# A change to a kernel

A Trainium2 kernel in raw Bass. Each change is traced through the code before it is run; then its result is given, and at the end why.

## The inputs

From the reference program:

~~~python
kernel_name = 'mk_gps_d2_gnn_r32_f13a30'
~~~

The reference program's inputs, by name, type and shape:

~~~text
x: float32 [3125, 256]
src: int32 [50000]
dst: int32 [50000]
edge_weight: float32 [50000]
L0_gnn_weight: float32 [256, 256]
L0_mix_W_qk: float32 [2, 256, 256]
L0_mix_b_qk: float32 [2, 256]
L0_mix_W_v: float32 [256, 256]
L0_mix_b_v: float32 [256]
L0_mix_gamma: float32 [256]
L0_mix_beta: float32 [256]
L0_ffn_router_w: float32 [32, 256]
L0_ffn_router_b: float32 [32]
L0_ffn_W1: float32 [32, 256, 64]
L0_ffn_b1: float32 [32, 64]
L0_ffn_W2: float32 [32, 64, 256]
L0_ffn_b2: float32 [32, 256]
L1_gnn_W_in: float32 [256, 256]
L1_gnn_b_in: float32 [256]
L1_gnn_W_agg: float32 [3, 256, 256]
L1_gnn_W_self: float32 [3, 256, 256]
L1_gnn_b_hid: float32 [3, 256]
L1_gnn_W_out: float32 [256, 256]
L1_gnn_b_out: float32 [256]
L1_mix_W_qkv: float32 [256, 768]
L1_mix_b_qkv: float32 [768]
L1_mix_W_out: float32 [256, 256]
L1_mix_b_out: float32 [256]
L1_ffn_Wr: float32 [256, 8]
L1_ffn_br: float32 [8]
L1_ffn_W1: float32 [8, 256, 512]
L1_ffn_b1: float32 [8, 512]
L1_ffn_W2: float32 [8, 512, 256]
L1_ffn_b2: float32 [8, 256]
L1_ffn_gamma: float32 [256]
L1_ffn_beta: float32 [256]
~~~

## The kernel

This version passes the check below. Parts that the changes do not touch are left out, as marked.

~~~python
from contextlib import ExitStack
import concourse.bass as bass
from concourse import mybir
F32 = mybir.dt.float32
BF16 = mybir.dt.bfloat16
F32R = mybir.dt.float32r
F16 = mybir.dt.float16
I32 = mybir.dt.int32
U32 = mybir.dt.uint32
ALU = mybir.AluOpType
ACT = mybir.ActivationFunctionType
AX = mybir.AxisListType.X
P = 128
N, D, E = 3125, 256, 50000
KD = D // P
T = -(-N // P)
TAIL = N - (T - 1) * P
NP = T * P
EC = -(-E // P)
EREST = E - (EC - 1) * P
UB = 8
UN = -(-EC // UB)
# ... lines 23 to 29 stand in the diff
RING = 8
AW = D + 1
EX, H0 = 32, 64
FT = -(-((N + EX * (P - 1)) // P) // 8) * 8
# ... lines 34 to 38 left out
LN_ASK = (1, 3, 4)
ROWTOT, POSITIONS, TABLE, EXPERT_PARTS, HEAVY_TOTAL, HEAVY_IDS, HEAVY_ROWS, HEAVY_REST, HEAVY_SEL, CHOSEN = range(1, 11)
# ... lines 41 to 46 stand in the diff
CH = [(c * 512, min(512, N - c * 512)) for c in range(-(-N // 512))]
def gps_kernel(nc, x, src, dst, edge_weight, gnn0_W, mix0_Wqk, mix0_bqk, mix0_Wv, mix0_bv, mix0_gamma,
# ... lines 49 to 51 left out
    adj = nc.dram_tensor("adj", [TRASH + SPARE, 2], F32).ap()
    adj_c = nc.dram_tensor("adj_c", [TRASH, 1], F16).ap()
    xT_d = nc.dram_tensor("xT_d", [NP, D], F32).ap()
    xs_d = nc.dram_tensor("xs_d", [FT * P, D], F32).ap()
    ys_d = nc.dram_tensor("ys_d", [FT * P, D], F32).ap()
    with ExitStack() as ctx:
# ... lines 58 to 60 left out
        def sem(name):
            if name not in sems:
                sems[name] = ctx.enter_context(nc.semaphore(name))
            return sems[name]
        misc = sb("misc", [P, 1280])
        edgeF = sb("edgeF", [P, 3 * UB * UN])
        x_sb = sb("x_sb", [P, T, D])
        rows = sb("rows", [P, T, D])
# ... lines 69 to 72 left out
        accF = sb("accF", [P, 6564])
# ... lines 74 to 78 left out
        gF = sb("gF", [P, 2048])
# ... lines 80 to 88 left out
        rowid = sb("rowid", [P, 1])
# ... lines 90 to 95 left out
        banks = [ctx.enter_context(nc.psum_tensor(f"bank{i}", [P, 512], F32)) for i in range(4)]
# ... lines 97 to 114 left out
        Kc = edgeF[:, 0:UB * UN]
        sums = edgeF[:, UB * UN:3 * UB * UN].rearrange("p (u c) -> p u c", c=2)
        valsP = edgeF[:, UB * UN:3 * UB * UN].bitcast(BF16).rearrange("p (u c) -> p u c", c=4)
        z = edgeF[:, 0:2 * D].rearrange("p (s n) -> p s n", s=2)
        hb = edgeF[:, 2 * D:4 * D].rearrange("p (s k n) -> p s k n", s=2, k=KD)
        pairs = [b.rearrange("p (n c) -> p n c", c=2)
                 for b in (hT[:, :, :].rearrange("p k n -> p (k n)"), vals[:, :, :].rearrange("p t d -> p (t d)"))]
        cpack = accF[:, 0:NP].bitcast(F16).rearrange("p (s n) -> p s n", s=2)
        into_parts = accF[:, 5888:5888 + T * T].rearrange("p (k t) -> p k t", t=T)
# ... lines 124 to 131 stand in the diff
        level, wT, res1, res2 = eR[:, EW * 13:EW * 14], *(eR[:, EW * i:EW * (i + 1)] for i in range(7, 10))
        seen = xT[:, :, :].rearrange("p k n -> p (k n)").bitcast(BF16).rearrange("p (k n) -> p k n", n=256)
        below = wB[:, 1992:1992 + 2 * (T - 1)]
        most, most_i, second = cnt[0:2 * (T - 1), 0:1], cntI[0:2 * (T - 1), 0:1], off[0:2 * (T - 1), 0:1]
        landed = eidx[0:1, 16:16 + 2 * (T - 1)].rearrange("p (c k) -> p c k", k=T - 1)
        need = endt[0:1, 0:T - 1]
        cross = gF[:, :].bitcast(BF16).rearrange("p (s b n) -> p s b n", s=2, b=2)
# ... lines 139 to 143 left out
        def same_at(n, b, a, end):
            first = sum((UB - j) * P // 2 for j in range(b))
            if n % 2 == 0:
                home = accF[:, NP + first:NP + first + (UB - b) * P // 2]
            elif b < 5:
                home = wB[:, first:first + (UB - b) * P // 2]
            else:
# ... lines 151 to 158 stand in the diff
        WqT = wA[:, 2048:2560].rearrange("p (k n) -> p k n", k=KD)
        bn = wA[:, 2560:3072].rearrange("p (k n) -> p k n", k=KD)
# ... lines 161 to 163 left out
        f_x = accF[:, 0:1024].rearrange("p (s n) -> p s n", s=4)
# ... lines 165 to 218 left out
        def pt(ap):
            return ap.rearrange("(t p) d -> p t d", p=P)
        def kp(ap):
            return ap.rearrange("(k p) n -> p k n", p=P)
        def row(ap):
            return ap.rearrange("(a n) -> a n", a=1)
# ... lines 225 to 231 stand in the diff
            return m * (t - a) // (b - a)
        def turned_count(j):
            return 16 * ((T + XR - 1 - j % XR) // XR + j // XR + 1)
        def after_product(engine, l, d):
            if d % CB == CB - 1:
                engine.wait_ge(sem("chunk_done"), (CC - 1) * (l * T - 1) + d // CB + 1)
            else:
                engine.wait_ge(sem("walked"), 10 * (l - 1) + d // 2 + 1 - (d > 9) - (d > 19))
        @block.sync
        def _(sp):
# ... lines 242 to 262 stand in the diff
            sp.dma_start(Wk, kp(mix0_Wqk[1])).then_inc(w, 16)
            sp.dma_start(Wq, kp(mix0_Wqk[0])).then_inc(w, 16)
            sp.dma_start(colb[:, 0:2], mix0_bqk[1].rearrange("(k p) -> p k", p=P), allow_slow_non_contiguous=True).then_inc(w, 16)
            sp.dma_start(colb[:, 2:4], mix0_bqk[0].rearrange("(k p) -> p k", p=P), allow_slow_non_contiguous=True).then_inc(w, 16)
            sp.dma_start(colb[:, 4:6], mix0_gamma.rearrange("(k p) -> p k", p=P), allow_slow_non_contiguous=True).then_inc(w, 16)
            sp.dma_start(colb[:, 6:8], mix0_beta.rearrange("(k p) -> p k", p=P), allow_slow_non_contiguous=True).then_inc(w, 16)
# ... lines 269 to 278 stand in the diff
                    first, others = (sp.value_load(landed[0:1, i, k:k + 1], min_val=16, max_val=16 * ((EC + 2 - i) // 3)) for i in range(2))
                else:
                    first, others = (16 * ((EC + 2 - i) // 3) for i in range(2))
# ... lines 282 to 284 left out
            def load_pairs(k):
                if k >= 2:
# ... lines 287 to 294 stand in the diff
                s = k % T
                sp.dma_start(counts[:, k % 2, :], adj_c[s * PANEL:(s + 1) * PANEL, :].rearrange("(p n) a -> p (n a)", p=P))\
                    .then_inc(sem(f"panel{k % 2}"), 16)
            sp.wait_ge(sem("zeros_stored"), 16 * ZP)
            sp.wait_ge(sem("et_done"), T)
            sp.wait_ge(sem("lam_done"), T)
            sp.wait_ge(sem("written_by"), 1)
# ... lines 302 to 322 left out
            sp.dma_start(rowb[0:1, 768:1024], row(gnn1_bout)).then_inc(w, 16)
            sp.dma_start(rowb[0:1, 1024:1280], row(mix1_bout)).then_inc(w, 16)
            sp.dma_start(first_bias, gnn1_bhid[0].rearrange("(k p) -> p k", p=P), allow_slow_non_contiguous=True).then_inc(w, 16)
            sp.dma_start(hid_bias[:, 2:6], gnn1_bhid[1:3].rearrange("l (k p) -> p (l k)", p=P), allow_slow_non_contiguous=True).then_inc(w, 16)
            sp.dma_start(qk_bias[:, 0, :], row(mix1_bqkv[D:2 * D]).to_broadcast([P, D])).then_inc(w, 16)
            sp.dma_start(qk_bias[:, 1, :], row(mix1_bqkv[0:D]).to_broadcast([P, D])).then_inc(w, 16)
# ... lines 329 to 339 left out
            for s in range(4):
                sp.wait_ge(sem(f"f_stored{s}"), 16 * FT // 4)
# ... lines 342 to 368 left out
            sp.dma_start(rowb[0:1, 512:520], row(ffn1_br)).then_inc(sem("wr_loaded"), 16)
# ... lines 370 to 382 left out
            sp.dma_start(bcast[:, :], row(ffn1_gamma).to_broadcast([P, D])).then_inc(w, 16)
            sp.dma_start(wB[:, 0:D], row(ffn1_beta).to_broadcast([P, D])).then_inc(w, 16)
            for c in range(9):
                sp.wait_ge(sem("out_ready"), c + 1)
                a, n = 3 * c, 3 if c < 8 else 0
                if n:
                    sp.dma_start(pt(out[a * P:(a + n) * P, :]), result[:, a:a + n, :]).then_inc(sem("out_stored"), 16)
                else:
                    sp.dma_start(out[a * P:N, :], result[0:TAIL, a, :]).then_inc(sem("out_stored"), 16)
            sp.wait_ge(sem("out_stored"), 16 * 9)
        @block.gpsimd
        def _(pool):
            c = sem("consts")
# ... lines 396 to 407 left out
            nc.gpsimd.tensor_scalar(rowok[:, :], rowid[:, :], float(TAIL), None, ALU.is_lt).then_inc(c, 1)
            for a, b in PARTS:
                nc.gpsimd.iota(place[:, a:b], pattern=[[1, b - a]], base=0, channel_multiplier=0).then_inc(sem("places"), 1)
            pool.wait_ge(sem("places"), 2)
            pool.wait_ge(sem("cleared"), 16 * (T + 1))
# ... lines 413 to 419 left out
            pool.wait_ge(sem("lin_taken"), 3 * T)
            nc.gpsimd.memset(f_w1[:, :, :, H0:P], 1.0).then_inc(sem("consts"), 1)
            pool.wait_ge(sem("consts"), 8)
            nc.gpsimd.memset(f_w2[H0:P, :, :], 0.0).then_inc(sem("consts"), 1)
            pool.wait_ge(sem("consts"), 9)
            nc.gpsimd.memset(f_h[H0:P, :, :], 1.0).then_inc(sem("consts"), 1)
            pool.wait_ge(sem("consts"), 10)
            pool.wait_ge(sem("zeros_stored"), 16 * ZP)
            pool.wait_ge(sem("routed"), POSITIONS)
            for t in range(T):
                pool.indirect_dma_start(xs_d, bass.IndirectOffsetOnAxis(ap=posI[0:tw(t), t:t + 1], axis=0),
                                        rows[0:tw(t), t, :], None).then_inc(sem("tokens_scattered"), 16)
# ... lines 432 to 443 left out
            for s in range(4):
                pool.wait_ge(sem(f"f_stored{s}"), 16 * FT // 4)
# ... lines 446 to 451 left out
            for g in range(3 * T):
                k = T + g
                pool.wait_ge(sem(f"panel{k % 2}"), panel_count(k))
                for c in range(CC):
                    if g >= 1:
                        if c < CC - 1:
                            pool.wait_ge(sem("chunk_done"), (CC - 1) * (g - 1) + c + 1)
# ... lines 459 to 462 left out
                    pool.wait_ge(sem("chunks"), CC * g + c + 1)
        @block.scalar
        def _(act):
            step = [0]
            def link(ins):
                step[0] += 1
                ins.then_inc(sem("act_step"), 1)
                act.wait_ge(sem("act_step"), step[0])
# ... lines 471 to 478 left out
            def take_linearT(first, chunks, dest, bias):
                for e in range(KD):
                    for c, (a, n) in enumerate(chunks):
                        i = e * len(chunks) + c
                        act.wait_ge(sem("lt_done"), first + i + 1)
                        nc.scalar.activation(dest[:, e, a:a + n], banks[2 + i % 2][:, 0:n], ACT.Identity,
                                             bias=bias[:, e:e + 1]).then_inc(sem("lt_taken"), 1)
            def square_key(k):
                act.wait_ge(sem("m_key"), k + 1)
                nc.scalar.activation(s_k2[:, k % 2, :], s_k2[:, k % 2, :], ACT.Square, accum_out=m1[:, 2:3]).then_inc(sem("m_square"), 1)
# ... lines 489 to 508 left out
            def take_rows(g):
                act.wait_ge(sem("next_done"), g + 1)
                nc.scalar.copy(rows[:, g % T, :], banks[3][:, 0:D]).then_inc(sem("next_rows"), 1)
# ... lines 512 to 532 left out
            def beside_block(g):
# ... lines 534 to 564 left out
                    take_high(l + 1, range(6, 8))
                if g in (T, 2 * T):
# ... lines 567 to 573 stand in the diff
                    u = n * UB + UB - 2 + b
                    last = nc.scalar.activation(cross[:, i, b, :], key_banks[:, (n + 1) % 2, :], ACT.Square, bias=Kc[:, u:u + 1], scale=-1.0)
                link(last)
                for b in range(2):
                    last = nc.scalar.activation(cross[:, i, b, :], cross[:, i, b, :], ACT.Relu, bias=ones[:, 0:1], scale=-1.0,
                                                accum_out=later2[:, i, b:b + 1])
                last.then_inc(sem("cross_ready"), 1)
# ... lines 581 to 598 stand in the diff
                    act.wait_ge(sem("lam_done"), t - 1)
                nc.scalar.copy(xt[0:tw(t), t % 2].rearrange("p k n -> p (k n)"), banks[t % 2][0:tw(t), 0:D])\
# ... lines 601 to 603 left out
            for k in range(KD):
                act.wait_ge(sem("mix_made"), k + 1)
                nc.scalar.copy(WqT[:, k, :], banks[k][:, 0:D]).then_inc(sem("mix_kept"), 1)
            act.wait_ge(sem("mix_made"), 2 * KD + 1)
            for k in range(KD):
                nc.scalar.copy(Mx[:, k, :], banks[2 + k][:, 0:D]).then_inc(sem("mix_kept"), 1)
# ... lines 610 to 617 stand in the diff
                    act.wait_ge(sem(f"counts_stored{k % 2}"), 16 * (k // 2))
                for t in range(T):
                    last = nc.scalar.activation(cpack[:, k % 2, t * P:(t + 1) * P], pairs[k % 2][:, t * P:(t + 1) * P, 1], ACT.Copy,
                                                accum_out=into_parts[:, k, t:t + 1])
                last.then_inc(sem("counts_packed"), 1)
                act.wait_ge(sem("counts_packed"), k + 1)
                act.dma_start(adj_c[k * PANEL:(k + 1) * PANEL, :].rearrange("(p n) a -> p (n a)", p=P), cpack[:, k % 2, :])\
# ... lines 625 to 627 left out
            act.wait_ge(sem("lin_taken"), 3 * T)
# ... lines 629 to 732 left out
        def _(dve):
            step = [0]
            V = nc.vector
            def link(ins):
                step[0] += 1
                ins.then_inc(sem("dve_step"), 1)
                dve.wait_ge(sem("dve_step"), step[0])
            def layer_norm(k, source, dest, ready, after=None, have_stats=False):
# ... lines 741 to 751 left out
                for t in range(T + 4):
                    if t < T:
                        V.tensor_scalar(dest[:, t, :], source[:, t, :], mv[:, t, 0:1], ln[:, 2, t:t + 1],
                                        ALU.subtract, ALU.mult).then_inc(sem(ready), 1)
                    if after and t >= 4:
                        after(t - 4)
            def newton(r, v, tmp):
                link(V.tensor_tensor(tmp, r, r, ALU.mult))
                link(V.tensor_tensor(tmp, tmp, v, ALU.mult))
# ... lines 761 to 772 stand in the diff
            V.tensor_tensor(order[:, 0:P], tri[:, :], ident[:, :], ALU.add)
            for b in range(UB):
                V.tensor_scalar(spare[:, b:b + 1], rowid[:, :], float(TRASH + b * P), None, ALU.add)
            dve.wait_ge(sem("edges_loaded"), 96)
            dve.wait_ge(sem("places"), 2)
            V.tensor_scalar(place, place, 18, None, ALU.logical_shift_left)
            link(V.tensor_scalar(t1, srcE, 7, None, ALU.logical_shift_right))
            V.tensor_scalar(level, t1, -1.0, float(T + 1), ALU.mult, ALU.add)
            link(V.tensor_scalar(ordered, t1, -1.0, float(T + 1), ALU.mult, ALU.add))
# ... lines 782 to 786 left out
            link(V.scalar_tensor_tensor(t1, t2, float(T), t1, ALU.mult, ALU.add))
            link(V.scalar_tensor_tensor(t1, t1, float(P), srcE, ALU.mult, ALU.add))
            A, B, C = (u.bitcast(I32) for u in unsorted)
            V.tensor_scalar(A, t1, (1 << 18) - 1, None, ALU.bitwise_and)
            V.tensor_scalar(C, wE, (1 << 15) - 1, None, ALU.bitwise_and)
            V.tensor_scalar(t2, t1, 18, None, ALU.logical_shift_right)
            link(V.tensor_scalar(B, wE, 15, (1 << 17) - 1, ALU.logical_shift_right, ALU.bitwise_and))
            link(V.tensor_scalar(t2, t2, 17, None, ALU.logical_shift_left))
            V.tensor_tensor(A, A, ordered, ALU.bitwise_or)
# ... lines 796 to 838 stand in the diff
                    u = n * UB + b
                    last = V.scalar_tensor_tensor(same_at(n, b, b, UB), key_banks[:, n % 2, b * P:UB * P], Kc[:, u:u + 1],
                                                  order[:, 0:(UB - b) * P], ALU.is_equal, ALU.mult, accum_out=later[:, n % 2, b:b + 1])
                last.then_inc(sem("same_ready"), 1)
            def merge(n):
# ... lines 844 to 846 left out
                V.tensor_tensor(off_spare, Kc[:, c], spare, ALU.subtract)
# ... lines 848 to 857 left out
                if n < UN - 1:
                    link(V.tensor_tensor(left2, left1, carry[:, i, :, :, 0], ALU.subtract))
                    link(V.tensor_copy(carry[:, i, :, :, 1], left2))
                    V.tensor_tensor(carry[:, i, :, :, 2], left2, carry[:, i, :, :, 1], ALU.subtract)\
                        .then_inc(sem("carry_ready"), 1)
            def edge_units(first, end):
                for n in range(first, end + 1):
                    if n < end:
                        find_same(n)
# ... lines 867 to 890 stand in the diff
                link(V.tensor_scalar(cntI[:, 0:nb], cntI[:, 0:nb], 7, None, ALU.logical_shift_right))
                link(V.tensor_copy(cnt[:, 0:nb], cntI[:, 0:nb]))
                link(V.tensor_tensor_scan(endt[:, 0:nb], ones[:, 0:nb], cnt[:, 0:nb], 0.0, ALU.mult, ALU.add))
                link(V.tensor_tensor(off[:, 0:nb], endt[:, 0:nb], cnt[:, 0:nb], ALU.subtract))
                link(V.tensor_scalar(off[:, 0:nb], off[:, 0:nb], float(P), -1.0, ALU.mult, ALU.add))
                link(V.tensor_tensor(off[:, 0:nb], off[:, 0:nb], pre, ALU.add))
            dve.wait_ge(sem("x_loaded"), 32)
            layer_norm(0, x_sb, rows, "normed")
            dve.wait_ge(sem("w_block0"), 11 * 16)
            for t in range(T):
                b = banks[4 + t % 2]
# ... lines 902 to 914 stand in the diff
            for k in range(KD):
                last = V.tensor_scalar(bn[:, k, :], banks[4 + k][:, 0:D], kinv[:, k:k + 1], None, ALU.mult)
# ... lines 917 to 925 left out
            for k in range(KD):
                link(V.tensor_scalar(bn[:, k, :], bn[:, k, :], bnmv[:, 2 * k:2 * k + 1], bnt[:, 4 + k:5 + k],
# ... lines 928 to 939 stand in the diff
                dve.wait_ge(sem(f"panel{k % 2}"), panel_count(k))
                if k >= 2:
                    dve.wait_ge(sem("dense_done"), k - 1)
                V.tensor_copy(wpack[:, k % 2, :], pairs[k % 2][:, :, 0]).then_inc(sem("weights_packed"), 1)
            def sum_degrees(k):
                V.tensor_reduce(deg_parts[:, k, :], pairs[k % 2][:, :, 1].rearrange("p (t a) -> p a t", a=P), AX, ALU.add)\
# ... lines 946 to 957 left out
            def take_logits(t):
                dve.wait_ge(sem("lin_done"), 2 * T + t + 1)
                V.tensor_tensor(r_lg[:, t, :], banks[4 + t % 2][:, 0:EX], rbias, ALU.add).then_inc(sem("lin_taken"), 1)
            dve.wait_ge(sem("zeros_stored"), 16 * ZP)
# ... lines 962 to 964 left out
            dve.wait_ge(sem("lin_taken"), 3 * T)
# ... lines 966 to 975 left out
            V.tensor_reduce(rowtot[:, 0:EX], r_oh, AX, ALU.add).then_inc(sem("routed"), 1)
# ... lines 977 to 991 left out
            V.tensor_copy(eidx[32:33, 0:FT], f_exp[32:33, :]).then_inc(sem("routed"), 1)
# ... lines 993 to 1008 left out
            V.tensor_reduce(rowtot[:, 0:1], into, AX, ALU.add).then_inc(sem("routed"), 1)
# ... lines 1010 to 1018 left out
            V.tensor_reduce(endt[:, 0:HS], h_work.rearrange("p t m -> p m t"), AX, ALU.add).then_inc(sem("routed"), 1)
# ... lines 1020 to 1063 left out
            dve.wait_ge(sem("f_y_ready"), FT + 2)
            V.tensor_tensor(heavy_rest, heavy_in[:, :, :, 1], heavy_near, ALU.subtract).then_inc(sem("routed"), 1)
# ... lines 1066 to 1070 left out
            def rows_out(t):
                b = banks[4 + t % 2]
                dve.wait_ge(sem("lin_done"), 3 * T + t + 1)
                V.tensor_tensor(rows[:, t, :], b[:, 0:D], gbias, ALU.add).then_inc(sem("lin_taken"), 1)
# ... lines 1075 to 1078 left out
            def cut_high(t):
                dve.wait_ge(sem("lin_taken"), 3 * T + t + 1)
# ... lines 1081 to 1085 left out
            def take_low(t):
                dve.wait_ge(sem("high_cut"), t + 1)
                V.tensor_tensor(hparts[:, t, D:2 * D], rows[:, t, :], hi_first[:, t % 4], ALU.subtract).then_inc(sem("low_done"), 1)
            dve.wait_ge(sem("heavy_stored"), 16)
            def prepare(j, i):
                a, b = GROUPS[j]
                if i < b - a:
                    t = a + i
                    dve.wait_ge(sem(f"gathered{t % RING}"), 16 * (t // RING + 1))
                    V.bn_stats(stats[:, t, :], x_sb[:, t, :]).then_inc(sem("x_added"), 1)
# ... lines 1096 to 1104 left out
                else:
                    t = a + i - (b - a) - 1
                    V.tensor_scalar(rows[:, t, :], x_sb[:, t, :], mv[:, t, 0:1], ln[:, 2, t:t + 1],
                                    ALU.subtract, ALU.mult).then_inc(sem("normed"), 1)
# ... lines 1109 to 1119 left out
            V.tensor_tensor(heavy_sel[:, :, :], iota[:, 1:HS + 1].unsqueeze(1).to_broadcast([P, T, HS]),
                            rank.unsqueeze(2).to_broadcast([P, T, HS]), ALU.is_equal).then_inc(sem("routed"), 1)
            def cut_pair(l, j):
# ... lines 1123 to 1125 left out
                V.tensor_scalar(hi_next[:, j % 2].bitcast(I32), rows[:, 2 * j:2 * j + 2, :].rearrange("p t d -> p (t d)").bitcast(I32),
                                -4096, None, ALU.bitwise_and).then_inc(sem("high_cut"), 1)
            def low_pair(l, j):
                dve.wait_ge(sem("high_cut"), T + 13 * (l - 1) + j + 1)
                after_product(dve, l, 2 * j + 1)
                V.tensor_tensor(hparts[:, 2 * j:2 * j + 2, D:2 * D], rows[:, 2 * j:2 * j + 2, :],
                                hi_next[:, j % 2].rearrange("p (t n) -> p t n", n=D), ALU.subtract).then_inc(sem("low_done"), 2)
# ... lines 1133 to 1179 left out
            def add_values(k):
                dve.wait_ge(sem("m_out"), k + 1)
                dve.wait_ge(sem("m_rows"), k + 1)
                V.tensor_tensor(x_sb[:, k, :], x_sb[:, k, :], banks[7][:, 0:D], ALU.add).then_inc(sem("m_out_taken"), 1)
# ... lines 1184 to 1219 left out
            def normalise(t):
# ... lines 1221 to 1224 left out
                V.tensor_scalar(rows[:, t, :], x_sb[:, t, :], mv[:, t, 0:1], r, ALU.subtract, ALU.mult).then_inc(sem("normed"), 1)
# ... lines 1226 to 1235 left out
            for g in range(3 * T):
# ... lines 1237 to 1254 left out
                if l == 2:
                    V.tensor_tensor(x_sb[:, s, :], x_sb[:, s, :], bias_out, ALU.add).then_inc(sem("x_biased"), 1)
# ... lines 1257 to 1273 left out
            V.tensor_scalar(ksum, ksum, 1.0 / N, None, ALU.mult).then_inc(sem("route_in"), 1)
# ... lines 1275 to 1279 left out
            def softmax8(k):
                link(V.tensor_reduce(s1, lg, AX, ALU.max))
                V.tensor_scalar(e8, lg, s1, None, ALU.subtract).then_inc(sem("asked"), 1)
# ... lines 1283 to 1299 left out
            V.tensor_scalar(top[0:1, 48:50], v8[:, 0:2], v8[:, 0:1], None, ALU.subtract).then_inc(sem("asked"), 1)
# ... lines 1301 to 1314 left out
            for c in range(9):
# ... lines 1316 to 1345 left out
                V.tensor_tensor(v, v, x_sb[:, a:b, :], ALU.add).then_inc(sem("out_ready"), 1)
        @block.tensor
        def _(pe):
# ... lines 1349 to 1366 left out
            def linear_tile(s, t, source, W, n, bias=None):
                pe.wait_ge(sem("lin_taken"), s * T + max(t - 1, 0)) if s or t >= 2 else None
# ... lines 1369 to 1378 left out
            def linearT(first, chunks, W):
                for e in range(KD):
                    for c, (a, n) in enumerate(chunks):
                        i = e * len(chunks) + c
                        if first + i >= 2:
                            pe.wait_ge(sem("lt_taken"), first + i - 1)
# ... lines 1385 to 1388 left out
            def bin_counts(nb, k):
                pe.wait_ge(sem("routed"), ROWTOT)
# ... lines 1391 to 1398 stand in the diff
                if n >= 3:
                    pe.wait_ge(sem("cross_ready"), n - 2)
                for b in range(UB):
                    u = n * UB + b
                    last = mm(key_banks[:, n % 2, b * P:(b + 1) * P], Kc[:, u:u + 1].to_broadcast([P, P]), ident[:, :],
                              start=True, stop=True)
                last.then_inc(sem("keys_spread"), 1)
# ... lines 1406 to 1421 left out
            def edge_units(first, end, between=None):
                ahead = min(end, UN - 1)
                spread_keys(first)
                spread_keys(first + 1)
                for n in range(first, end):
                    if n + 2 <= ahead:
                        spread_keys(n + 2)
                    merge_unit(n)
                    if between is not None and n == first + 1:
                        between()
                pe.wait_ge(sem("unit_ready"), end)
            def turn_counts():
                pe.wait_ge(sem("counted"), 1)
                tr(banks[0][0:2 * (T - 1), 0:P], below, ident[:, :]).then_inc(sem("turned_counts"), 1)
# ... lines 1436 to 1451 stand in the diff
                if t < T:
                    if t >= 2:
# ... lines 1454 to 1469 left out
            pe.wait_ge(sem("mix_kept"), KD)
            pe.wait_ge(sem("bn_ready"), KD)
            pe.wait_ge(sem("lt_taken"), KD * len(CH))
# ... lines 1473 to 1478 left out
                last = mm(banks[6][0:1, 0:D], colb[:, 2 + k:3 + k], bn[:, k, :], start=k == 0, stop=k == KD - 1)
            last.then_inc(sem("mix_made"), 1)
# ... lines 1481 to 1491 stand in the diff
                    pe.wait_ge(sem("dense_taken"), k - 1)
                for d in range(T):
                    last = mm(banks[k % 2][:, 0:D], wpack[:, k % 2, d * P:(d + 1) * P], rows[:, d, :],
                              start=d == 0, stop=d == T - 1)
                last.then_inc(sem("dense_done"), 1)
            pe.wait_ge(sem("lin_taken"), 2 * T)
            pe.wait_ge(sem("mix_kept"), 2 * KD + 2)
            for s in range(T):
                dense(s)
            pe.wait_ge(sem("mix_kept"), 2 * KD + 2)
# ... lines 1502 to 1513 left out
            pe.wait_ge(sem("lin_taken"), 3 * T)
# ... lines 1515 to 1564 left out
            pe.wait_ge(sem("consts"), 10)
# ... lines 1566 to 1579 left out
            for t in range(T + 2):
                if t < T:
                    transpose(2, t)
                if t >= 2:
                    u = t - 2
                    pe.wait_ge(sem("tr_taken"), 2 * T + u + 1)
                    pe.wait_ge(sem("lin_taken"), 3 * T + max(u - 1, 0))
# ... lines 1587 to 1682 left out
            def block(g):
                l, s = divmod(g, T)
                def between(d):
# ... lines 1686 to 1710 left out
                for d in range(T):
                    between(d)
                    if d % CB == 0:
                        pe.wait_ge(sem("chunks"), CC * g + d // CB + 1)
# ... lines 1715 to 1727 left out
            pe.wait_ge(sem("lin_taken"), 4 * T)
# ... lines 1729 to 1791 left out
~~~

## The check

Each version is built for the chip and then run in the instruction-level simulator with its race detector on. The run must end, and the outputs must be finite and agree with the reference within bounds. A version can fail by a data race, a semaphore race, a deadlock, NaN or inf, wrong values, a read of memory that it has not written, or a refusal by the build. The simulator fills memory that was never written with NaN and refuses most reads of bytes that still belong to an earlier tile.

## Change 1, to the kernel above

~~~diff
--- before.py
+++ after.py
@@ -23,7 +23,7 @@
 EW = UB * UN
 HALF = (UN // 2) * UB
 PARTS = ((0, HALF), (HALF, EW))
-ASIDE = (0, 6, 9, 12, 15, UN)
+EA = E // P
 PANEL = P * NP
 TRASH = T * PANEL
 SPARE = 2 * UB * P
@@ -41,6 +41,7 @@
 HS, HP = 24, 64
 PACE, ZP = 8, 14
 CC, CB = 5, 5
+SLICES = 5
 XR = 4
 EXACT = 2048.0
 CAPACITY = float(-(-N * 5 // (4 * EX1)))
@@ -124,8 +125,8 @@
         deg_parts = wA[:, 0:T * P].rearrange("p (k a) -> p k a", a=P)
         wpack = xT[:, :, :]
         ohF = oh[:, :, :].rearrange("p a b -> p (a b)")
-        zeros, order = ohF[:, 0:400], ohF[:, 512:1024].bitcast(BF16)
-        eR = rows[:, :, :].rearrange("p t w -> p (t w)")
+        zeros, row_zeros, order = gF[:, 0:NP // 2], ohF[:, 0:256], ohF[:, 512:1024].bitcast(BF16)
+        eR = accF
         srcE, dstE, wE, place, t1, t2, ordered = (eR[:, EW * i:EW * (i + 1)].bitcast(I32) for i in range(7))
         unsorted = [eR[:, EW * i:EW * (i + 1)] for i in range(7, 10)]
         arranged = [eR[:, EW * i:EW * (i + 1)] for i in range(10, 13)]
@@ -151,8 +152,6 @@
                 first -= sum((UB - j) * P // 2 for j in range(5))
                 home = accF[:, 5504 + first:5504 + first + (UB - b) * P // 2]
             return home.bitcast(BF16)[:, (a - b) * P:(end - b) * P]
-        def group_of(n):
-            return sum(n >= a for a in ASIDE[1:-1])
         W0V = wA[:, 0:1024].rearrange("p (k n) -> p k n", k=KD)
         Wk = wA[:, 1024:1536].rearrange("p (k n) -> p k n", k=KD)
         Wq = wA[:, 1536:2048].rearrange("p (k n) -> p k n", k=KD)
@@ -225,7 +224,8 @@
         def tw(t):
             return P if t < T - 1 else TAIL
         def panel_count(k):
-            return 16 * (k // 2 + 1)
+            mine = (T + 1 - k % 2) // 2
+            return 16 * (SLICES * (k // 2 + 1) if k < T else SLICES * mine + k // 2 + 1 - mine)
         def prepared(j, t):
             a, b = GROUPS[j]
             m = 2 * (GROUPS[j + 2][1] - GROUPS[j + 2][0]) + 1 if j + 2 < len(GROUPS) else 0
@@ -242,21 +242,13 @@
             ld = sem("edges_loaded")
             sp.wait_ge(sem("pads_set"), 3)
             for tile, a in ((srcE, src), (dstE, dst), (wE.bitcast(F32), edge_weight)):
-                full = (P - 1) * EC
-                sp.dma_start(tile[0:P - 1, 0:EC], a[0:full].rearrange("(p u) -> p u", u=EC)).then_inc(ld, 16)
-                sp.dma_start(tile[P - 1:P, 0:E - full], row(a[full:E])).then_inc(ld, 16)
+                sp.dma_start(tile[:, 0:EA], a[0:P * EA].rearrange("(p u) -> p u", u=EA)).then_inc(ld, 16)
+                sp.dma_start(tile[0:E - P * EA, EA:EA + 1], a[P * EA:E].rearrange("(p u) -> p u", u=1)).then_inc(ld, 16)
             def after_edges(u):
                 sp.wait_ge(sem(f"edges_added{u % 3}"), 16 * (u // 3 + 1))
             sp.wait_ge(sem("pads_set"), 4)
-            for s in range(T):
-                sp.dma_start(adj[s * PANEL:(s + 1) * PANEL, :].rearrange("(p a n) c -> p a (n c)", p=P, a=16),
-                             zeros.unsqueeze(1).to_broadcast([P, 16, 400])).then_inc(sem("cleared"), 16)
-                if s == T - 6:
-                    sp.wait_ge(sem("pads_set"), 5)
-                    sp.dma_start(x_sb[:, 0:T - 1, :], pt(x[0:(T - 1) * P, :])).then_inc(sem("x_loaded"), 16)
-                    sp.dma_start(x_sb[0:TAIL, T - 1, :], x[(T - 1) * P:N, :]).then_inc(sem("x_loaded"), 16)
-            sp.dma_start(adj[TRASH:TRASH + SPARE, :].rearrange("(p n) c -> p (n c)", p=P),
-                         zeros[:, 0:2 * SPARE // P]).then_inc(sem("cleared"), 16)
+            sp.dma_start(x_sb[:, 0:T - 1, :], pt(x[0:(T - 1) * P, :])).then_inc(sem("x_loaded"), 16)
+            sp.dma_start(x_sb[0:TAIL, T - 1, :], x[(T - 1) * P:N, :]).then_inc(sem("x_loaded"), 16)
             w = sem("w_block0")
             sp.dma_start(W0V[:, :, 0:D], kp(gnn0_W)).then_inc(w, 16)
             sp.dma_start(W0V[:, :, D:2 * D], kp(mix0_Wv)).then_inc(w, 16)
@@ -269,10 +261,16 @@
             sp.dma_start(bcast[:, :], row(mix0_bv).to_broadcast([P, D])).then_inc(w, 16)
             sp.dma_start(rw, ffn0_rw).then_inc(w, 16)
             sp.dma_start(rbias, row(ffn0_rb).to_broadcast([P, EX])).then_inc(w, 16)
+            sp.wait_ge(sem("pads_set"), 6)
+            for s in range(T):
+                sp.dma_start(adj[s * PANEL:(s + 1) * PANEL, :].rearrange("(p a n) c -> p a (n c)", p=P, a=4),
+                             zeros.unsqueeze(1).to_broadcast([P, 4, NP // 2])).then_inc(sem("cleared"), 16)
+            sp.dma_start(adj[TRASH:TRASH + SPARE, :].rearrange("(p n) c -> p (n c)", p=P),
+                         zeros[:, 0:2 * SPARE // P]).then_inc(sem("cleared"), 16)
             xs_flat = xs_d.rearrange("(p i a n) d -> p i a (n d)", p=P, i=ZP, a=4)
             for i in range(ZP):
                 after_edges(PACE * (1 + i))
-                sp.dma_start(xs_flat[:, i], zeros[:, 0:FT * D // (4 * ZP)].unsqueeze(1).to_broadcast([P, 4, FT * D // (4 * ZP)]))\
+                sp.dma_start(xs_flat[:, i], row_zeros.unsqueeze(1).to_broadcast([P, 4, FT * D // (4 * ZP)]))\
                     .then_inc(sem("zeros_stored"), 16)
             def panel_written(k):
                 if k < T - 1:
@@ -287,8 +285,10 @@
                     sp.wait_ge(sem("deg_summed"), k - 1)
                     sp.wait_ge(sem("counts_packed"), k - 1)
                 panel_written(k)
-                sp.dma_start(pairs[k % 2], adj[k * PANEL:(k + 1) * PANEL, :].rearrange("(p n) c -> p n c", p=P))\
-                    .then_inc(sem(f"panel{k % 2}"), 16)
+                panel = adj[k * PANEL:(k + 1) * PANEL, :].rearrange("(p a j n) c -> p a j (n c)", p=P, a=CC, j=SLICES)
+                home = pairs[k % 2].rearrange("p (a j n) c -> p a j (n c)", a=CC, j=SLICES)
+                for j in range(SLICES):
+                    sp.dma_start(home[:, :, j, :], panel[:, :, j, :]).then_inc(sem(f"panel{k % 2}"), 16)
             def load_panel(k):
                 if k >= T + 2:
                     sp.wait_ge(sem("chunks"), CC * (k - T - 1))
@@ -567,7 +567,7 @@
                     take_last_high(l)
             def find_across(n):
                 i = n % 2
-                act.wait_ge(sem("keys_spread"), n + 2 + group_of(n))
+                act.wait_ge(sem("keys_spread"), n + 2)
                 if n >= 2:
                     act.wait_ge(sem("sums_done"), n)
                 for b in range(2):
@@ -581,18 +581,13 @@
             def edge_units(first, end):
                 for n in range(first, min(end, UN - 1)):
                     find_across(n)
-            act.wait_ge(sem("consts"), 7)
-            act.wait_ge(sem("keys_ready"), 1)
-            edge_units(ASIDE[0], ASIDE[1])
             sqrt_of(0)
             take_transposed(0, xT)
-            edge_units(ASIDE[1], ASIDE[2])
             take_linearT(0, CH, hT, colb[:, 0:2])
             act.wait_ge(sem("kmax_ready"), 1)
             for k in range(KD):
                 nc.scalar.activation(hT[:, k, 0:N], hT[:, k, 0:N], ACT.Exp, bias=kmax[:, k:k + 1],
                                      accum_out=ksum[:, k:k + 1]).then_inc(sem("exp_ready"), 1)
-            edge_units(ASIDE[2], ASIDE[3])
             for t in range(T):
                 act.wait_ge(sem("et_done"), t + 1)
                 if t >= 2:
@@ -610,8 +605,10 @@
             nc.scalar.copy(rowb[0:1, 256:512], banks[6][0:1, 0:D]).then_inc(sem("mix_kept"), 1)
             act.wait_ge(sem("mix_made"), 2 * KD + 2)
             nc.scalar.copy(rwT, banks[0][:, 0:2 * EX].rearrange("p (k n) -> p k n", k=KD)).then_inc(sem("mix_kept"), 1)
-            edge_units(ASIDE[3], ASIDE[4])
-            edge_units(ASIDE[4], ASIDE[5])
+            act.wait_ge(sem("consts"), 7)
+            act.wait_ge(sem("keys_ready"), 1)
+            act.wait_ge(sem("cleared"), 16 * (T + 1))
+            edge_units(0, UN)
             for k in range(T):
                 act.wait_ge(sem(f"panel{k % 2}"), panel_count(k))
                 if k >= 2:
@@ -761,12 +758,12 @@
                 link(V.tensor_scalar(tmp, tmp, -0.5, 1.5, ALU.mult, ALU.add))
                 link(V.tensor_tensor(r, r, tmp, ALU.mult))
             V.memset(zero_row, 0.0)
-            last_part = E - (P - 1) * EC
-            V.memset(srcE[:, last_part:EW], T * P).then_inc(sem("pads_set"), 1)
-            V.memset(dstE[:, last_part:EW], UB * P).then_inc(sem("pads_set"), 1)
-            V.memset(wE[:, last_part:EW], 0).then_inc(sem("pads_set"), 1)
+            V.memset(srcE[:, EA:EW], T * P).then_inc(sem("pads_set"), 1)
+            V.memset(dstE[:, EA:EW], UB * P).then_inc(sem("pads_set"), 1)
+            V.memset(wE[:, EA:EW], 0).then_inc(sem("pads_set"), 1)
+            V.memset(x_sb[:, T - 1, :], 0.0).then_inc(sem("pads_set"), 1)
             V.memset(zeros, 0.0).then_inc(sem("pads_set"), 1)
-            V.memset(x_sb[:, T - 1, :], 0.0).then_inc(sem("pads_set"), 1)
+            V.memset(row_zeros, 0.0).then_inc(sem("pads_set"), 1)
             V.memset(order[:, P:UB * P], 1.0)
             V.memset(valsP[:, :, 3], 1.0)
             dve.wait_ge(sem("consts"), 7)
@@ -796,43 +793,26 @@
             V.tensor_tensor(C, C, ordered, ALU.bitwise_or)
             link(V.tensor_tensor(B, B, t2, ALU.bitwise_or))
             link(V.tensor_tensor(B, B, ordered, ALU.bitwise_or))
-            for n in range(0, UN, 2):
+            for h, (a, b) in enumerate(PARTS):
+                for k in range(T - 1):
+                    last = V.tensor_scalar(seen[:, h * (T - 1) + k, 0:b - a], level[:, a:b], float(T + 1 - k), None, ALU.is_ge, ALU.add,
+                                           accum_out=below[:, h * (T - 1) + k:h * (T - 1) + k + 1])
+            last.then_inc(sem("counted"), 1)
+            def sort_round(r):
+                n = 2 * r
                 parts = ((n, *PARTS[0]), (n + 1, *PARTS[1])) if n < UN - 1 else ((n, *PARTS[1]),)
                 for u, a, b in parts:
                     for s in range(3):
                         last = V.max(out=arranged[s][:, u * UB:(u + 1) * UB], in_=unsorted[s][:, a:b])
                 link(last)
-                if n == UN - 1:
-                    break
-                for u, a, b in parts:
-                    c = u * UB
-                    for s in range(3):
-                        last = V.scalar_tensor_tensor(unsorted[s][:, a:b], unsorted[s][:, a:b], arranged[s][:, c + UB - 1:c + UB],
-                                                      unsorted[s][:, a:b], ALU.is_lt, ALU.mult)
-                link(last)
-            A, B, C = (u.bitcast(I32) for u in arranged)
-            V.tensor_scalar(t1, A, 26, None, ALU.logical_shift_right)
-            V.tensor_scalar(t2, A, (1 << 18) - 1, None, ALU.bitwise_and)
-            V.tensor_scalar(place, B, 17, 1, ALU.logical_shift_right, ALU.bitwise_and)
-            V.tensor_scalar(B, B, (1 << 17) - 1, None, ALU.bitwise_and)
-            link(V.tensor_scalar(C, C, (1 << 15) - 1, None, ALU.bitwise_and))
-            V.scalar_tensor_tensor(Kc, place, float(1 << 18), t2, ALU.mult, ALU.add)
-            link(V.tensor_scalar(B, B, 15, None, ALU.logical_shift_left))
-            V.scalar_tensor_tensor(Kc, t1, float(-PANEL), Kc, ALU.mult, ALU.add)
-            link(V.tensor_tensor(wT.bitcast(I32), B, C, ALU.bitwise_or))
-            V.tensor_scalar(Kc, Kc, float((T + 1) * PANEL), None, ALU.add)
-            link(V.tensor_copy(valsP[:, :, 0], wT))
-            link(V.tensor_tensor(res1, wT, valsP[:, :, 0], ALU.subtract))
-            link(V.tensor_copy(valsP[:, :, 1], res1))
-            link(V.tensor_tensor(res2, res1, valsP[:, :, 1], ALU.subtract))
-            V.tensor_copy(valsP[:, :, 2], res2).then_inc(sem("keys_ready"), 1)
-            for h, (a, b) in enumerate(PARTS):
-                for k in range(T - 1):
-                    last = V.tensor_scalar(seen[:, h * (T - 1) + k, 0:b - a], level[:, a:b], float(T + 1 - k), None, ALU.is_ge, ALU.add,
-                                           accum_out=below[:, h * (T - 1) + k:h * (T - 1) + k + 1])
-            last.then_inc(sem("counted"), 1)
+                if n < UN - 1:
+                    for u, a, b in parts:
+                        for s in range(3):
+                            last = V.scalar_tensor_tensor(unsorted[s][:, a:b], unsorted[s][:, a:b], arranged[s][:, (u + 1) * UB - 1:(u + 1) * UB],
+                                                          unsorted[s][:, a:b], ALU.is_lt, ALU.mult)
+                    link(last)
             def find_same(n):
-                dve.wait_ge(sem("keys_spread"), n + 1 + group_of(n))
+                dve.wait_ge(sem("keys_spread"), n + 1)
                 if n >= 1:
                     dve.wait_ge(sem("cross_ready"), n)
                 for b in range(UB):
@@ -867,24 +847,6 @@
                     if n > first:
                         merge(n - 1)
                 dve.wait_ge(sem("unit_ready"), end)
-            edge_units(ASIDE[0], 2)
-            dve.wait_ge(sem("turned_counts"), 1)
-            link(V.tensor_reduce(most, banks[0][0:2 * (T - 1), 0:P], AX, ALU.max))
-            V.tensor_scalar(second, rowid[0:2 * (T - 1), :], float(T - 1), -1.0, ALU.is_ge, ALU.add)
-            link(V.tensor_scalar(most_i, most, float(UB - 1), None, ALU.add))
-            link(V.tensor_scalar(most_i, most_i, 3, None, ALU.logical_shift_right))
-            link(V.scalar_tensor_tensor(most, most_i, 2.0, second, ALU.mult, ALU.add))
-            link(V.tensor_scalar(most_i, most, 2731.0, 700.0, ALU.mult, ALU.add))
-            link(V.tensor_scalar(most_i, most_i, 10, None, ALU.logical_shift_right))
-            V.tensor_copy(most, most_i).then_inc(sem("counted"), 1)
-            dve.wait_ge(sem("turned_counts"), 2)
-            link(V.tensor_copy(need, banks[1][0:1, 0:T - 1]))
-            link(V.tensor_tensor(need, need, banks[1][0:1, T - 1:2 * (T - 1)], ALU.max))
-            link(V.tensor_scalar(need, need, 1.0, 16.0, ALU.max, ALU.mult))
-            for i in range(2):
-                last = V.tensor_scalar(landed[0:1, i, :], need, float(16 * ((EC + 2 - i) // 3)), None, ALU.min)
-            last.then_inc(sem("written_by"), 1)
-            edge_units(2, ASIDE[1])
             def slots_of(nb, pre, total, k):
                 dve.wait_ge(sem("totals"), 1)
                 link(V.tensor_scalar(cntI[:, 0:nb], total, float(P - 1), None, ALU.add))
@@ -902,13 +864,17 @@
                 dve.wait_ge(sem("lin_done"), t + 1)
                 V.tensor_copy(rows[:, t, :], b[:, 0:D])
                 V.tensor_tensor(vals[:, t, :], b[:, D:2 * D], bcast[:, :], ALU.add).then_inc(sem("lin_taken"), 1)
+                if t % 5 == 4:
+                    sort_round(t // 5)
             dve.wait_ge(sem("lin_taken"), T)
-            edge_units(ASIDE[1], ASIDE[2])
+            for r in range(5, 10):
+                sort_round(r)
             dve.wait_ge(sem("lt_taken"), KD * len(CH))
             for k in range(KD):
                 last = V.tensor_reduce(kmax[:, k:k + 1], hT[:, k, 0:N], AX, ALU.max, negate=True)
             last.then_inc(sem("kmax_ready"), 1)
-            edge_units(ASIDE[2], ASIDE[3])
+            for r in range(10, 19):
+                sort_round(r)
             dve.wait_ge(sem("exp_ready"), KD)
             link(V.reciprocal(kinv, ksum))
             dve.wait_ge(sem("lam_done"), T)
@@ -928,12 +894,46 @@
                                      ALU.subtract, ALU.mult))
                 V.tensor_scalar(bn[:, k, :], bn[:, k, :], colb[:, 4 + k:5 + k], colb[:, 6 + k:7 + k],
                                 ALU.mult, ALU.add).then_inc(sem("bn_ready"), 1)
-            edge_units(ASIDE[3], ASIDE[4])
             for t in range(T):
                 dve.wait_ge(sem("lin_done"), T + t + 1)
                 V.tensor_tensor(x_sb[:, t, :], x_sb[:, t, :], banks[4 + t % 2][:, 0:D], ALU.add)\
                     .then_inc(sem("lin_taken"), 1)
-            edge_units(ASIDE[4], ASIDE[5])
+                if t % 4 == 3:
+                    sort_round(19 + t // 4)
+            A, B, C = (u.bitcast(I32) for u in arranged)
+            V.tensor_scalar(t1, A, 26, None, ALU.logical_shift_right)
+            V.tensor_scalar(t2, A, (1 << 18) - 1, None, ALU.bitwise_and)
+            V.tensor_scalar(place, B, 17, 1, ALU.logical_shift_right, ALU.bitwise_and)
+            V.tensor_scalar(B, B, (1 << 17) - 1, None, ALU.bitwise_and)
+            link(V.tensor_scalar(C, C, (1 << 15) - 1, None, ALU.bitwise_and))
+            V.scalar_tensor_tensor(Kc, place, float(1 << 18), t2, ALU.mult, ALU.add)
+            link(V.tensor_scalar(B, B, 15, None, ALU.logical_shift_left))
+            V.scalar_tensor_tensor(Kc, t1, float(-PANEL), Kc, ALU.mult, ALU.add)
+            link(V.tensor_tensor(wT.bitcast(I32), B, C, ALU.bitwise_or))
+            V.tensor_scalar(Kc, Kc, float((T + 1) * PANEL), None, ALU.add)
+            link(V.tensor_copy(valsP[:, :, 0], wT))
+            link(V.tensor_tensor(res1, wT, valsP[:, :, 0], ALU.subtract))
+            link(V.tensor_copy(valsP[:, :, 1], res1))
+            link(V.tensor_tensor(res2, res1, valsP[:, :, 1], ALU.subtract))
+            V.tensor_copy(valsP[:, :, 2], res2).then_inc(sem("keys_ready"), 1)
+            edge_units(0, 2)
+            dve.wait_ge(sem("turned_counts"), 1)
+            link(V.tensor_reduce(most, banks[0][0:2 * (T - 1), 0:P], AX, ALU.max))
+            V.tensor_scalar(second, rowid[0:2 * (T - 1), :], float(T - 1), -1.0, ALU.is_ge, ALU.add)
+            link(V.tensor_scalar(most_i, most, float(UB - 1), None, ALU.add))
+            link(V.tensor_scalar(most_i, most_i, 3, None, ALU.logical_shift_right))
+            link(V.scalar_tensor_tensor(most, most_i, 2.0, second, ALU.mult, ALU.add))
+            link(V.tensor_scalar(most_i, most, 2731.0, 700.0, ALU.mult, ALU.add))
+            link(V.tensor_scalar(most_i, most_i, 10, None, ALU.logical_shift_right))
+            V.tensor_copy(most, most_i).then_inc(sem("counted"), 1)
+            dve.wait_ge(sem("turned_counts"), 2)
+            link(V.tensor_copy(need, banks[1][0:1, 0:T - 1]))
+            link(V.tensor_tensor(need, need, banks[1][0:1, T - 1:2 * (T - 1)], ALU.max))
+            link(V.tensor_scalar(need, need, 1.0, 16.0, ALU.max, ALU.mult))
+            for i in range(2):
+                last = V.tensor_scalar(landed[0:1, i, :], need, float(16 * ((EC + 2 - i) // 3)), None, ALU.min)
+            last.then_inc(sem("written_by"), 1)
+            edge_units(2, UN)
             def take_dense(k):
                 dve.wait_ge(sem("dense_done"), k + 1)
             def pack_weights(k):
@@ -1391,8 +1391,6 @@
                 mm(banks[7][:, 0:nb], tri[:, :], rowtot[:, 0:nb], start=True, stop=True)
                 mm(banks[7][:, 32:32 + nb], ones[:, :], rowtot[:, 0:nb], start=True, stop=True)\
                     .then_inc(sem("totals"), 1)
-            pe.wait_ge(sem("consts"), 7)
-            pe.wait_ge(sem("keys_ready"), 1)
             def spread_keys(n):
                 if n >= 2:
                     pe.wait_ge(sem("same_ready"), n - 1)
@@ -1436,16 +1434,12 @@
                 pe.wait_ge(sem("counted"), 2)
                 mm(banks[1][0:1, 0:2 * (T - 1)], most, ident[0:2 * (T - 1), 0:2 * (T - 1)], start=True, stop=True)\
                     .then_inc(sem("turned_counts"), 1)
-            edge_units(ASIDE[0], ASIDE[1], between=turn_counts)
+            pe.wait_ge(sem("consts"), 7)
             transposes(0)
             pe.wait_ge(sem("w_block0"), 11 * 16)
             pe.wait_ge(sem("tr_taken"), T)
             linear(0, xT, W0V, 2 * D)
-            pe.wait_ge(sem("lin_taken"), T)
-            edge_units(ASIDE[1], ASIDE[2])
             linearT(0, CH, Wk)
-            pe.wait_ge(sem("lt_taken"), KD * len(CH))
-            edge_units(ASIDE[2], ASIDE[3])
             pe.wait_ge(sem("exp_ready"), KD)
             pe.wait_ge(sem("lin_taken"), T)
             for t in range(T + 1):
@@ -1481,11 +1475,12 @@
             for k in range(KD):
                 last = tr(banks[0][:, k * EX:(k + 1) * EX], rw[:, k * P:(k + 1) * P], ident[0:EX, 0:EX])
             last.then_inc(sem("mix_made"), 1)
-            pe.wait_ge(sem("mix_kept"), 2 * KD + 2)
-            edge_units(ASIDE[3], ASIDE[4])
+            pe.wait_ge(sem("mix_kept"), 2 * KD + 1)
             linear(1, xT, Mx, D, rowb[0:1, 256:512])
             pe.wait_ge(sem("lin_taken"), 2 * T)
-            edge_units(ASIDE[4], ASIDE[5])
+            pe.wait_ge(sem("mix_kept"), 2 * KD + 2)
+            pe.wait_ge(sem("keys_ready"), 1)
+            edge_units(0, UN, between=turn_counts)
             def dense(k):
                 pe.wait_ge(sem("weights_packed"), k + 1)
                 if k >= 2:
~~~

### Trace

1. The diff, in order.
   - Constants: `ASIDE` goes; `EA = 390` and `SLICES = 5` come in. The others are T=25, NP=3200, EC=391, UN=49, EW=392, PARTS (0,192),(192,392), FT=56, ZP=14.
   - Views: `zeros` becomes `gF[:, 0:1600]`, `row_zeros` is `ohF[:, 0:256]`, `eR` moves from `rows` to `accF`. `group_of` goes.
   - `panel_count` is rewritten.
   - SP: new edge layout, x loaded earlier, adj clearing after the weights with 4×1600 broadcasts, `load_pairs` in five DMAs.
   - ACT: all edge units come after the `rwT` copy, behind a wait on `cleared`.
   - DVE: new pad order, counting moved early, sort rounds spread out, key building and edge units after linear(1).
   - PE: edge units in one run after linear(1).

2. Edge loads. `tile[:, 0:EA]` takes 49920 edges; `tile[0:E - P * EA, EA:EA + 1]` takes the other 80. The memsets cover columns 390 and 391 and increment `pads_set` to 3, on which SP waits. Six DMAs give 96, matching `edges_loaded` 96. The innermost dim has size 1 with unit step, so the 80 runs are slow but legal. Every column is written: partitions 0–79 keep one pad, the other 48 keep two, 176 in all. Can pads collide where they did not before? Source 3200 gives level 1. Destination 1024 places the pad row past the 1024 `spare` rows in the 2048-row SPARE region. Equal keys in different partitions are the ordinary duplicate case. The place bits in `ordered` keep sort words unique within each part of a partition, so the `is_lt` removal drops exactly eight.

3. Zero shapes. A panel has 409600·2/128 = 6400 words per partition, = 4·1600. The spare region needs 2·2048/128 = 32. For xs, 56·256/56 = 256 words, the width of `row_zeros`. All match.

4. Pad counts. The order is src, dst, w, x_sb (4), zeros (5), row_zeros (6). SP waits 4 before x, and 6 before clearing. Both zero views are written before their DMAs, and `x_loaded` 32 still comes from two DMAs. `w_block0` still has 2+2+4+3 = 11 loads.

5. Does `cross`, which is all of gF, overwrite zeros while clearing DMAs still read them? ACT now has `act.wait_ge(sem("cleared"), 16 * (T + 1))` before `edge_units(0, UN)`. There are 25 panel DMAs plus one spare, so 26·16 = 416 is the full total, not an intermediate value. That also orders the DVE memset before ACT's writes through SP. Closed for `cross`. Whether an omitted view such as `xt` uses gF earlier is not printed.

6. `row_zeros` is read by the xs DMAs, which are paced by `edges_added`. It shares ohF with `order` at 512:1024, which is disjoint; later users of `oh` come after DVE's `zeros_stored` wait.

7. accF layout. eR uses 14·392 = 5488 of 6564 words: arranged 3920–5096, level 5096–5488, wT/res1/res2 2744–3920. Even `same_at` homes cover 3200–5504, and odd ones with b≥5 cover 5504–5888. Does `find_same(0)` destroy live edge words? Level is last read in the early counting loop, arranged and res in the block ending in `keys_ready`. `find_same` waits `keys_spread`, which PE raises only after `keys_ready`. DVE reads therefore precede its writes, with a semaphore between. `cpack` at 0–3200 is written by ACT after its edge units, also downstream of `keys_ready`. `into_parts` starts at 5888. Closed.

8. `seen` lies over xT. DVE now writes it before `layer_norm(0)`, and ACT writes xT only after the transposes of normalised rows. DVE work and its links lie between, so the write is ordered through `normed`. `below` at wB 1992:2040 must survive until `turn_counts`; odd `same_at` homes reach only 1920, so they do not touch it. The omitted wB views cannot be examined.

9. Sort rounds. Calls: t=4,9,14,19,24 give r=0–4; then 5–9; then 10–18; t=3,7,11,15,19,23 give 19–24. Each round runs once, in order. First round: units 0 and 1. r=23: 46 and 47. r=24: unit 48 from PARTS[1] only, with no removal. That fills 49·8 = 392 columns. The max results are linked before the removals read them, and the removals are linked before the next round. The Trainium skill warns that consecutive Vector operations do not secure a read after write without a semaphore; `link(last)` supplies it, including after round 24, before `A` is unpacked.

10. Unpacking and key code is moved text with the same links. `keys_ready` rises on the last `valsP` copy, and PE and ACT both wait for it.

11. Key-spread count. PE spreads 0 and 1, then `n + 2 <= ahead` with ahead=48 gives 2..48: 49 increments. `find_same(n)` waits n+1, at most 49. `find_across(n)` runs 0..47 and waits n+2, at most 49. Old groups spread the boundary unit twice, which is what `group_of` counted; with one group it is rightly gone.

12. Deadlock at the split? DVE does `edge_units(0, 2)`: same 0, same 1 with merge 0, merge 1, then `unit_ready` 2. PE: spread 2 needs same_ready 1, merge 0; spread 3 needs same_ready 2 and cross_ready 1, merge 1, then `turn_counts`. `counted` 1 was raised early; DVE raises 2 after `turned_counts` 1. PE has finished merge 1 before blocking, so nothing cycles. `edge_units(2, UN)` starts merges at 2. ACT's added wait needs only SP's clearing, which needs only DVE's early memsets.

13. PE waits. linear(1) waits `mix_kept` 2·KD+1 = 5: two WqT, two Mx, one bias row. It reads Mx and `rowb`, so 5 suffices; the sixth, rwT from bank 0, is waited before the edge units. `lin_taken` 2T frees linear's output banks before spreading. Removed `lt_taken` and `lin_taken` waits: linearT keeps its per-chunk waits, and `exp_ready` plus `lin_taken` T follow it. Moved `consts` 7 still precedes the transposes.

14. Panels. `(p a j n)` has n = 3200/25 = 128, and `home[:, :, j, :]` is [128,5,256] on both sides with a contiguous last dim. The union over j covers the panel. Counts: k=0 gives 80; k=24 gives 16·5·13 = 1040; k=25: mine=12, 16·(60+1) = 976; k=26: 16·(65+1) = 1056. Consumers wait full totals, so partial DMA increments cannot satisfy them; reuse at k≥2 waits on the consumers of k−2.

15. SP's pair loads overwrite hT and vals only after `et_done`, `lam_done` and `written_by`; the last now rises later, with no return dependency.

16. No fault follows from the printed code. The riskiest new access is `zeros` in gF beneath `cross`, closed by `act.wait_ge(sem("cleared"), 16 * (T + 1))`; next is eR in accF beneath `same_at`, closed by `keys_ready`. What remains is an omitted view of gF, accF or wB live in the middle phase. The forecast is a pass.

Verdict before the run: it passes the check (chance of passing: 77 in 100).

### Result

The version passed the check. It also gave the right result on a Trainium2 chip.

## Why change 1 passed

A near version failed with a data race:

~~~text
RaceCondition: Single-core race (core 0)
WRITE(gF) without proper synchronization with prior op READ(gF) that updates cleared to 400, but this WRITE only waited on cleared >= 0. The prior op is SDMA packets on HWDGE queue of SP (qSPDynamicHW) engines 0,1,2,3,4,5,6,7,8,9,10,11,12,13,14,15 (#43 on engine 0).
Prior Instruction I-101 :  SP DMACopy out=[dt.float32@adj_set+19660800:[[1600, 512], [1, 1], [1, 1600]]] in=[dt.float32@gF_set:[[2048, 128], [0, 4], [1, 1600]]] queue=qSPDynamicHW mode=Copy oob_is_err=True cce_op=AluOpType.bypass single_packet=False ant_dge_precooked=False  update:S[cleared]+=16
[cut]
~~~

From that version to this one:

~~~diff
--- before.py
+++ after.py
@@ -608,4 +608,5 @@
             act.wait_ge(sem("consts"), 7)
             act.wait_ge(sem("keys_ready"), 1)
+            act.wait_ge(sem("cleared"), 16 * (T + 1))
             edge_units(0, UN)
             for k in range(T):
~~~

The easiest place to break was `zeros`, which this change moves to `gF[:, 0:NP // 2]`. SP's clearing DMAs read it, and `cross`, written by ACT in `find_across`, covers all of `gF`.

SP issues 25 panel DMAs and one spare DMA on `cleared`, so the full total is 26·16 = 416. That is exactly `act.wait_ge(sem("cleared"), 16 * (T + 1))`, placed before `edge_units(0, UN)`. The rule comes from a skill page: the Trainium skill's DMA page says that only the full increment proves the data has landed.

The near version lacks only that line. ACT waited on `consts` and `keys_ready`, and neither follows the DMAs. Its message names a READ of gF by I-101 that brings `cleared` to 400. That is the 25th panel DMA: its output offset 19660800 is 24·819200, panel 24. The unordered WRITE(gF) waited on `cleared >= 0`. The message does not print the writer; it is likely ACT's first `Square` into `cross`.

The other moved storage, `eR` in `accF`, holds because `find_same` starts only after `keys_ready`, through PE's `keys_spread`. The simulator and the chip both ran this version correctly.

The trace in hindsight. The forecast was right. Step 5 decided it: it asked whether `cross` overwrites `zeros` under the clearing DMAs and closed it with the 416 wait, the very line the near version lacks. Step 16 ranked that access first. The recounts agree: 176 pads, 25 sort rounds, 49 key spreads, and panel totals of 80, 1040, 976 and 1056. Steps 5, 8 and 16 left doubts on omitted views of `gF`, `wB` and `accF`; the pass settles these for this version under the race detector. Step 12 relied on omitted merge code for part of its no-cycle argument, and the run ended.

To carry over. When a DMA source buffer is moved onto storage that another engine later writes, check that this engine waits, itself or through another engine's signal, for the DMAs' full semaphore total, counting every DMA on it, before its first write.
